# A change to a kernel

A Trainium2 kernel in raw Bass. Each change is traced through the code before it is run; then its result is given, and at the end why.

## The inputs

From the reference program:

~~~python
kernel_name = 'mk_xattn_ffn_d4_seqx_r8_3784f4'
~~~

The reference program's inputs, by name, type and shape:

~~~text
x: float32 [8, 256, 128]
ctx_1024: float32 [8, 512, 128]
fside_BxS2_0: float32 [8, 512]
mask_Bx1xSxS2_ik0: int32 [8, 1, 256, 512]
mask_BxS2_bf1: bool [8, 512]
L0_ffn_router_w: float32 [16, 128]
L0_ffn_router_b: float32 [16]
L0_ffn_w1: float32 [512, 128]
L0_ffn_b1: float32 [512]
L0_ffn_w2: float32 [128, 512]
L0_ffn_b2: float32 [128]
L1_xattn_Wv: float32 [128, 128]
L1_xattn_Wk: float32 [128, 128]
L1_xattn_Wq: float32 [128, 128]
L1_xattn_Wo: float32 [128, 128]
L1_xattn_bo: float32 [128]
L1_ffn_norm1_w: float32 [128]
L1_ffn_w1: float32 [512, 128]
L1_ffn_act_scale: float32 [1]
L1_ffn_act_bias: float32 [1]
L1_ffn_norm2_w: float32 [512]
L1_ffn_w2: float32 [128, 512]
L2_xattn_Wq: float32 [1024, 128]
L2_xattn_Wkv: float32 [2048, 128]
L2_xattn_Wout: float32 [128, 1024]
L2_xattn_b_out: float32 [128]
L2_ffn_wqkv: float32 [2, 128, 1536]
L2_ffn_q_scale: float32 [2, 64]
L2_ffn_k_scale: float32 [2, 64]
L2_ffn_wo: float32 [2, 512, 128]
L2_ffn_ln_g: float32 [2, 128]
L2_ffn_ln_b: float32 [2, 128]
L2_ffn_w1: float32 [2, 128, 682]
L2_ffn_b1: float32 [2, 682]
L2_ffn_w2: float32 [2, 341, 128]
L2_ffn_b2: float32 [2, 128]
L3_xattn_wq: float32 [128, 128]
L3_xattn_bq: float32 [128]
L3_xattn_wk: float32 [128, 128]
L3_xattn_bk: float32 [128]
L3_xattn_wv: float32 [128, 128]
L3_xattn_bv: float32 [128]
L3_xattn_wo: float32 [128, 128]
L3_xattn_bo: float32 [128]
L3_ffn_clip_x: float32 [1]
L3_ffn_clip_down: float32 [1]
L3_ffn_w_gate: float32 [352, 128]
L3_ffn_w_up: float32 [352, 128]
L3_ffn_w_down: float32 [128, 352]
~~~

## The kernel

This version passes the check below. Parts that the changes do not touch are left out, as marked.

~~~python
import numpy as np
import concourse.bass as bass
from concourse import mybir
from contextlib import ExitStack
F32 = mybir.dt.float32
BF16 = mybir.dt.bfloat16
I32 = mybir.dt.int32
U8 = mybir.dt.uint8
ACT = mybir.ActivationFunctionType
ALU = mybir.AluOpType
AX = mybir.AxisListType
P = 128
B = 8
D = 128
S = 256
KV = 512
TPB = S // P
CPB = KV // P
# ... lines 19 to 21 left out
HEADS = 16
# ... lines 23 to 26 left out
        self.sem = ctx.enter_context(nc.semaphore(name))
        self.before = 0
    def after(self, n):
        return self.sem, n + self.before
# ... lines 31 to 37 left out
    def index(self, u, m):
        return (self.lead + u * self.per + m) % len(self.banks)
    def bank(self, u, m):
        return self.banks[self.index(u, m)]
# ... lines 42 to 44 left out
    def full(self, i, u, m):
        s, n = self.at(i, u, m)
        return self.filled[s].after(n + 1)
# ... lines 48 to 52 left out
    def drains(self, u, m):
        return self.drained[self.index(u, m)].sem
# ... lines 55 to 79 left out
        self.unit_copied = [sig("even_unit_copied"), sig("odd_unit_copied")]
        self.scores_ready = sig("scores_ready")
        self.max_ready = sig("max_ready")
        self.probs_ready = sig("probs_ready")
        self.turned = sig("turned")
        self.turned_copied = sig("turned_copied")
        self.pv_done = sig("pv_done")
        self.pv_copied = sig("pv_copied")
        self.sums_inverted = sig("sums_inverted")
        self.inv_step = sig("inv_step")
        self.inv_split = sig("inv_split")
# ... lines 91 to 94 left out
        self.passed = sig("passed")
# ... lines 96 to 101 left out
        self.unshifted = sig("unshifted")
        self.rotated = sig("rotated")
# ... lines 104 to 116 left out
        self.zeroed = sig("zeroed")
        self.h_moved = sig("h_moved")
# ... lines 119 to 162 left out
    at = at_bf = 0
# ... lines 164 to 203 left out
        self.halves = [range(w * tiles // 2, (w + 1) * tiles // 2) for w in range(2)]
# ... lines 205 to 238 left out
        sb = lambda name, shape, dt=F32: sbuf(m, ctx, f"{name}_l0x", shape, dt)
        norm = Norm(m, ctx, NT, "l0x", buffers=1)
        ctxT = sb("ctxT", [P, (B + 1) * KV])
        rows = sb("rows", [P, (B + 1) * CPB, D])
        xnT = sb("xnT", [P, (B + 2) * S])
        xs = [sb(f"xs{u}", [P, S]) for u in range(2)]
        nmax, sums, inv = sb("nmax", [P, 2, TPB]), sb("sums", [P, 2, TPB]), sb("inv", [P, 2, TPB])
        probs = [sb(f"probs{j}", [P, KV]) for j in range(TPB)]
        pT = [sb(f"pT{j}", [P, CPB, P]) for j in range(TPB)]
        TURNS = NT // 4
        ring = Ring([psum(m, ctx, f"ring{n}_l0x", [P, 512]) for n in range(2)], m.filled, m.drained, 0, lead=TURNS)
        first = lambda f: (0, 0, f - ring.lead)
        s_ps = [psum(m, ctx, f"s_ps{j}_l0x", [P, KV]) for j in range(TPB)]
        t_ps = [psum(m, ctx, f"t_ps{j}_l0x", [P, KV]) for j in range(TPB)]
# ... lines 253 to 316 left out
                def scores(i, u, j):
                    b = 2 * i + u
                    if j == 0:
                        pe.wait_ge(*m.h_moved.after(b + 1))
                    pe.matmul(s_ps[j][:], xs[u][:, j * P:(j + 1) * P], ctxT[:, bass.ds(b * KV, KV)], start=True, stop=True)\
                        .then_inc(m.scores_ready.sem, 1)
# ... lines 323 to 349 left out
def turn_all(m, pe, act, ring, first, src, dst, at0=0):
    for f in range(NT // 4):
        at = first(at0 + f)
# ... lines 353 to 361 left out
def l0_block_ffn(m):
    nc, d, x, k = m.nc, m.dram, m.x, m.consts
    NB, TOP, HC = 16, 4, 4
    LOW, CHOSEN = -3.0e38, 3.0e38
    T, BT = B * S, 512
    STEPS, TS = T // BT, BT // P
    with ExitStack() as ctx:
        sb = lambda name, shape, dt=F32: sbuf(m, ctx, f"{name}_l0f", shape, dt)
# ... lines 370 to 378 left out
        hT = sb("hT", [P, HC, T])
# ... lines 380 to 382 left out
        CHOICE = STEPS * HC
        SPREAD = CHOICE + 2
        ring = Ring([psum(m, ctx, f"ring{n}_l0f", [P, BT]) for n in range(4)], m.filled, m.drained, HC // 2, lead=TURNS + 1)
# ... lines 386 to 510 left out
def head_attention(m, tag, hd, wq, wk, wv, wo, bo, bq=None, bk=None, bv=None, mask=None, key_mask=None, key_bias=None):
    nc, d, x, k = m.nc, m.dram, m.x, m.consts
    small = hd == D // HEADS
    G = 4 if small else 2
    NG = HEADS // G
# ... lines 516 to 518 left out
    VF = 1 if small else CPB * VW // 512
    UNITS = HEADS * TPB
# ... lines 521 to 525 left out
    DEEP, RING = (4, 2) if small else (2, 4)
    LAST, SUMS, SPREAD = 0, 1, 2
    OUT = SPREAD + NG // 2
    Q = OUT + 1
    K = Q + (0 if small else HEADS * S // 512)
    V = K + (1 if small else 0)
    GROUP = V + VF
    PER = GROUP + NG - 1
    after = {LAST: 2, SUMS: 3, OUT: 13} if small else {LAST: 1, SUMS: 2, OUT: 9}
# ... lines 535 to 538 left out
    order = sorted(range(PER), key=lambda f: (after[f], f < GROUP, f))
    in_halves = lambda f: f == LAST or f >= GROUP
    steps = [[(f, 1) for f in order if in_halves(f) and after[f] == n - 1] + [(f, 0) for f in order if after[f] == n] for n in range(UNITS)]
    due = [[f for f in order if after[f] + in_halves(f) == n] for n in range(UNITS)]
    assert max(after[f] for f in range(Q, V)) < UNITS - DEEP and max(after[f] for f in range(GROUP)) < UNITS - 1
    with ExitStack() as ctx:
        norm = Norm(m, ctx, NT, tag, buffers=1)
        sb = lambda name, shape, dt=F32: sbuf(m, ctx, f"{name}_{tag}", shape, dt)
# ... lines 547 to 554 left out
        nmax = sb("nmax", [P, 2, UNITS])
        sums = sb("sums", [P, 2, TPB, HEADS])
        inv = sb("inv", [P, TPB * HEADS])
        inv_rest, nothing = sb("inv_rest", [P, TPB * HEADS]), sb("nothing", [P, TPB * HEADS])
        inv_parts = sb("inv_parts", [P, TPB, 3, HEADS], BF16)
        invT = sb("invT", [P, S], BF16)
        probs = [sb(f"probs{n}", [P, KV]) for n in range(2 * DEEP)]
        minus_s = [sb(f"minus_s{n}", [P, KV]) for n in range(2 * DEEP)]
        pT = [sb(f"pT{n}", [P, G, CPB, S]) for n in range(2)]
        o = [sb(f"o{u}", [P, NG, S]) for u in range(2)]
        padded, first_zeros, later_zeros, zeros = [], [], [], [o[1][:], xnT[:, B * S:], nothing[:], invT[:]]
        if small:
            PAIR = HEADS // 2
# ... lines 568 to 602 left out
        ring = Ring([psum(m, ctx, f"ring{n}_{tag}", [P, 512]) for n in range(RING)], m.filled, m.drained, PER,
                    lead=TURNS + (TURNS if small else 0) + GROUP - Q)
        T0 = 1 if small else 0
        s_ps = [psum(m, ctx, f"s_ps{n}_{tag}", [P, KV]) for n in range(DEEP)]
        t_ps = [psum(m, ctx, f"t_ps{n}_{tag}", [P, KV]) for n in range(2)]
# ... lines 608 to 611 left out
        turn = lambda i, u, f: (i, u, order.index(f))
        prepared = lambda f: first(0) if small and f == K else (0, 0, f - GROUP)
        last_turn = lambda i, u: (i - 1 + u, 1 - u)
        ahead = lambda i, u, n: (i, u, n) if n < UNITS else (i + u, 1 - u, n - UNITS)
# ... lines 616 to 625 left out
        with nc.Block() as block:
# ... lines 627 to 780 left out
                def drain(i, u, f, at, unused=False):
                    if unused and V <= f:
                        dve.wait_ge(*ring.full(*at))
                        dve.sem_inc(ring.drains(*at[1:]), 1)
                        return
                    if SPREAD <= f < OUT:
                        if f == SPREAD:
                            dve.wait_ge(*(ring.empty(*turn(i, u, LAST)) if i is not PAIRS else ring.empty(PAIRS, 0, LAST)))
                        dve.wait_ge(*ring.full(*at))
                        g = 2 * (f - SPREAD)
                        og = o[1 - u][:, g:g + 2, :].rearrange("p g t -> p (g t)")
                        dve.tensor_tensor(og, ring.bank(*at[1:])[:], og, ALU.mult).then_inc(ring.drains(*at[1:]), 1)
                    if f == OUT:
                        dve.wait_ge(*ring.full(*at))
                        rows = m.x_padded[:, bass.ds(TPB * (2 * i + u), TPB), :]
                        dve.tensor_tensor(rows, ring.bank(*at[1:])[:, 0:TPB * D].rearrange("p (t d) -> p t d", d=D), rows, ALU.add)\
                            .then_inc(ring.drains(*at[1:]), 1)
                    if V <= f < GROUP:
                        dve.wait_ge(*ring.full(*at))
                        if small:
                            to = v[1 - u][:].rearrange("p c (h w) -> p (c h) w", w=W)[:, :, 0:hd]
                            dve.tensor_copy(to, ring.bank(*at[1:])[:].rearrange("p (n e) -> p n e", e=hd)).then_inc(ring.drains(*at[1:]), 1)
                        else:
                            c, half = divmod(f - V, VW // 512)
                            dve.tensor_copy(v[1 - u][:, c, cols512(half)], ring.bank(*at[1:])[:]).then_inc(ring.drains(*at[1:]), 1)
# ... lines 806 to 856 left out
            def _(act):
                def drain(i, u, f, at, unused=False):
                    if unused and f < V:
                        act.wait_ge(*ring.full(*at))
                        act.sem_inc(ring.drains(*at[1:]), 1)
                        return
                    if in_halves(f):
                        act.wait_ge(*ring.full(*at))
                        to = o[1 - u][:, NG - 1, :] if f == LAST else o[u][:, f - GROUP, :]
                        act.activation(to, ring.bank(*at[1:])[:, 0:S], ACT.Copy).then_inc(ring.drains(*at[1:]), 1)
                    if f == SUMS:
                        act.wait_ge(*ring.full(*at))
                        act.activation(invT[0:3 * HEADS, :], ring.bank(*at[1:])[0:3 * HEADS, 0:S], ACT.Copy).then_inc(ring.drains(*at[1:]), 1)
                    if Q <= f < K:
                        act.wait_ge(*ring.full(*at))
                        h = 2 * (f - Q)
                        act.activation(q[1 - u][:, h:h + 2, :].rearrange("p h s -> p (h s)"), ring.bank(*at[1:])[:], ACT.Copy)\
                            .then_inc(ring.drains(*at[1:]), 1)
                    if K <= f < V:
                        act.wait_ge(*ring.full(*at))
                        to = k_all[:]
                        if bk is None:
                            act.activation(to, ring.bank(*at[1:])[:], ACT.Copy).then_inc(ring.drains(*at[1:]), 1)
                        else:
                            act.activation(to, ring.bank(*at[1:])[:], ACT.Identity, bias=bk_s[:, 0:1]).then_inc(ring.drains(*at[1:]), 1)
# ... lines 882 to 893 left out
                if small:
                    act.wait_ge(*m.ready_made.after(1))
                    for f in range(TURNS):
# ... lines 897 to 901 left out
                        else:
                            act.activation(q_all[:, cols512(f)], ring.bank(*at[1:])[:], ACT.Identity, bias=bq_s[:, 0:1],
                                           scale=hd ** -0.5).then_inc(ring.drains(*at[1:]), 1)
                for f in range(V if small else Q, GROUP):
                    drain(-1, 1, f, prepared(f))
                def exponential(i, u, n):
                    h, j = divmod(n, TPB)
                    act.wait_ge(*m.max_ready.after(UNITS * (2 * i + u) + n + 1))
                    act.activation(probs[n % (2 * DEEP)][:], minus_s[n % (2 * DEEP)][:], ACT.Exp, bias=nmax[:, u, n:n + 1], scale=-1.0,
                                   accum_out=sums[:, u, j, h:h + 1]).then_inc(m.probs_ready.sem, 1)
# ... lines 912 to 934 left out
            def _(pe):
# ... lines 936 to 1005 left out
                def scores(i, u, n):
                    h, j = divmod(n, TPB)
                    out = s_ps[n % DEEP][:]
                    if small and n == 0:
                        pe.wait_ge(*m.stacked[u].after(16 * NSTACK * (i + 1)))
                    pe.matmul(out, q[u][:, h, j * P:(j + 1) * P], kT[u][:, h // 2, :] if small else ctxT[u][:], start=True, stop=True)\
                        .then_inc(m.scores_ready.sem, 1)
# ... lines 1013 to 1092 left out
def pair_attention(m, tag, wq, wk, wv, wo, bo, bq=None, bk=None, bv=None, mask=None, mask_t=None, key_bias=None):
    nc, d, x, k = m.nc, m.dram, m.x, m.consts
    HD, PP = D // HEADS, HEADS // 2
    T = B * PP
    LEAD = 7
    NST, NV = 3, 2
# ... lines 1099 to 1105 left out
    XT, Q, K, V, MX, OT, ONT, OUT = range(8)
# ... lines 1107 to 1120 left out
    with ExitStack() as ctx:
        sb = lambda name, shape, dt=F32: sbuf(m, ctx, f"{name}_{tag}", shape, dt)
# ... lines 1123 to 1130 left out
        kT = [sb(f"kT{u}", [P, PP, KV], BF16) for u in range(NST)]
# ... lines 1132 to 1135 left out
        nmax = [sb(f"nmax{u}", [P, TPB, 2, 4]) for u in range(2)]
# ... lines 1137 to 1139 left out
        pT = [sb(f"pT{u}", [P, 2, CPB, S]) for u in range(4)]
# ... lines 1141 to 1154 left out
        s_ps = [psum(m, ctx, f"s_ps{n}_{tag}", [P, KV]) for n in range(2)]
# ... lines 1156 to 1177 left out
        with nc.Block() as block:
# ... lines 1179 to 1275 left out
            def _(pool):
# ... lines 1277 to 1306 left out
                def split_max(b, half):
# ... lines 1308 to 1313 left out
                    nothing = zero[:, 0:TPB * 8].rearrange("p (t w n) -> p t w n", t=TPB, w=2)
# ... lines 1315 to 1330 left out
                order = []
# ... lines 1332 to 1343 left out
            def _(dve):
# ... lines 1345 to 1352 left out
                def scale(b):
# ... lines 1354 to 1373 left out
                def normalise(b, j):
                    heads = misc[:].rearrange("p (h w) -> p h w", w=32)
                    dve.wait_ge(*is_filled(OT, b, j))
                    dve.reciprocal(inv[:, j, :], heads[:, :, HD]).then_inc(m.sums_inverted.sem, 1)
                    dve.wait_ge(*m.sums_inverted.after(TPB * b + j + 1))
                    dve.tensor_tensor(on[:, j, :].rearrange("p (h e) -> p h e", e=HD), heads[:, :, 0:HD],
                                      inv[:, j, :].unsqueeze(2).to_broadcast([P, HEADS, HD]), ALU.mult).then_inc(m.misc_drained.sem, 1)
# ... lines 1381 to 1423 left out
            def _(act):
# ... lines 1425 to 1436 left out
                def drain(job, b, half):
# ... lines 1438 to 1495 left out
            def _(pe):
# ... lines 1497 to 1553 left out
                def scores(t, j):
                    b, p = divmod(t, PP)
                    if p == 0 and j == 0:
                        pe.wait_ge(*landed(m.stack_landed, b, STACKED))
                    for w in range(2):
                        if 2 * t + j >= 1:
                            pe.wait_ge(*m.s_drained[w].after(2 * t + j))
                        rows = slice(64 * w, 64 * w + R1)
                        pe.matmul(s_ps[w][:], q[b % NST][rows, p, j * P:(j + 1) * P], kT[b % NST][rows, p, :], start=True, stop=True)\
                            .then_inc(m.s_filled[w].sem, 1)
# ... lines 1564 to 1629 left out
def l1_bit_ffn(m):
    nc, d, x, k = m.nc, m.dram, m.x, m.consts
    H = 512
    HC = H // P
    STEPS = 4
    TS = NT // STEPS
    EPS_NORM, EPS_Q, QMAX = 1e-8, 1e-5, 127.0
    with ExitStack() as ctx:
        sb = lambda name, shape, dt=F32: sbuf(m, ctx, f"{name}_l1f", shape, dt)
# ... lines 1639 to 1653 left out
        t_ps = [psum(m, ctx, f"t_ps{j}_l1f", [P, 512]) for j in range(2)]
# ... lines 1655 to 1665 left out
        with nc.Block() as block:
# ... lines 1667 to 1750 left out
            def _(act):
# ... lines 1752 to 1759 left out
                def square_hidden(i):
                    act.wait_ge(*m.scales_ready.after(1))
                    for j in range(TS):
                        act.wait_ge(*m.scores_ready.after(TS * i + j + 1))
                        act.sem_inc(m.passed.sem, 1)
                        act.activation(h[:, bass.ds(TS * i + j, 1), :].rearrange("p t n -> p (t n)"), h_ps[j][:], ACT.Relu,
                                       scale=cc[0][:, bass.ds(TS * i + j, 1)]).then_inc(m.act_step.sem, 1)
# ... lines 1767 to 1775 left out
                    for j in range(TS):
                        act.activation(junk[:, j, :], h[:, bass.ds(TS * i + j, 1), :].rearrange("p t n -> p (t n)"), ACT.Square,
                                       accum_out=ss[1][:, bass.ds(TS * i + j, 1)]).then_inc(m.squares_summed.sem, 1)
# ... lines 1779 to 1835 left out
        at = first(w)
        bank = ring.bank(*at[1:])[:].rearrange("p (t e) -> p t e", e=half)
# ... lines 1838 to 1845 left out
def local_attention(m, layer):
    nc, d, x, k = m.nc, m.dram, m.x, m.consts
    NH, HD = 8, 64
    INNER = NH * HD
    NG = NH // 2
    BAND = 3 * P
    TILES = (slice(0, P), slice(P, BAND))
    DEEP, RING = 2, 4
    QK = 0
    TURN = QK + 2 * TPB
    V = TURN + 2 * TPB
    LAST = V + TPB
    SUMS = LAST + 1
    SPREAD = SUMS + 1
# ... lines 1860 to 1871 stand in the diff
    with ExitStack() as ctx:
        sb = lambda name, shape, dt=F32: sbuf(m, ctx, f"{name}_l2a{layer}", shape, dt)
        wqkv = sb("wqkv", [P, 3 * INNER])
        wo = sb("wo", [P, NG, D])
        scales = sb("scales", [P, 2, HD])
        ta, tb = sb("ta", [P, 2, TPB, HD]), sb("tb", [P, 2, TPB, HD])
        hb = sb("hb", [P, NT, D])
        hT = sb("hT", [P, (B + 3) * S])
        hs = [sb(f"hs{u}", [P, S]) for u in range(2)]
        qk = sb("qk", [P, TPB, 2, NH, HD])
        sq = sb("sq", [P, TPB, 2 * INNER])
# ... lines 1883 to 1889 stand in the diff
        sums = sb("sums", [P, 2, TPB, NH])
        inv, inv_rest, nothing = [sb(n, [P, TPB * NH]) for n in ("inv", "inv_rest", "nothing")]
        inv_parts = sb("inv_parts", [P, TPB, 3, HEADS], BF16)
        invT = sb("invT", [P, S], BF16)
        minus_s = [sb(f"minus_s{n}", [P, BAND]) for n in range(2 * DEEP)]
        probs = [sb(f"probs{n}", [P, BAND]) for n in range(2 * DEEP)]
        pT = [sb(f"pT{n}", [P, 2, 3, P]) for n in range(2)]
        o = [sb(f"o{u}", [P, NG, S]) for u in range(2)]
        ring = Ring([psum(m, ctx, f"ring{n}_l2a{layer}", [P, 512]) for n in range(RING)], m.filled, m.drained, PER,
                    lead=SHIFTS + TURNS + len(AHEAD_OF_LOOP))
        s_ps = [psum(m, ctx, f"s_ps{n}_l2a{layer}", [P, 512]) for n in range(DEEP)]
        t_ps = [psum(m, ctx, f"t_ps{n}_l2a{layer}", [P, 512]) for n in range(2)]
        first = lambda f: (0, 0, f - ring.lead)
# ... lines 1903 to 1909 stand in the diff
            for hf in range(2):
                to, of = slice(32 * hf, 32 * hf + 32), slice(32 - 32 * hf, 64 - 32 * hf)
                eng.tensor_tensor(other[:, j, w, :, to], qk[:, j, w, :, of], tb[:, w, j, to].unsqueeze(1).to_broadcast([P, NH, 32]),
                                  ALU.mult).then_inc(m.rotated.sem, 1)
        with nc.Block() as block:
            @block.sync
            def _(sp):
                for dst, src in ((wqkv[:], d["L2_ffn_wqkv"][layer]),
                                 (wo[:], d["L2_ffn_wo"][layer].rearrange("(g p) n -> p g n", p=P)),
                                 (scales[:, 0, :], d["L2_ffn_q_scale"][layer].partition_broadcast(P)),
                                 (scales[:, 1, :], d["L2_ffn_k_scale"][layer].partition_broadcast(P))):
                    sp.dma_start(dst, src).then_inc(m.loaded.sem, 16)
# ... lines 1922 to 1934 stand in the diff
                    heads = lambda t: t[:].rearrange("p (t h) -> p t h", h=NH)
                    pool.wait_ge(*m.sums_inverted.after(b + 1))
                    pool.tensor_tensor(part(0), heads(inv), heads(nothing), ALU.add).then_inc(m.inv_step.sem, 1)
# ... lines 1938 to 1940 left out
                    pool.tensor_tensor(part(1), heads(inv_rest), heads(nothing), ALU.add).then_inc(m.inv_step.sem, 1)
                    pool.wait_ge(*m.inv_step.after(3 * b + 3))
                    pool.tensor_tensor(part(2), heads(inv_rest), part(1), ALU.subtract).then_inc(m.inv_split.sem, 1)
                def rotate(b, at):
                    for j in range(TPB):
                        if not (isinstance(b, int) and b == 0):
                            pool.wait_ge(*m.step.after(CHAIN * (b - 1) + 2 * TPB + j + 1))
                            pool.sem_inc(m.passed.sem, 1)
# ... lines 1949 to 1955 stand in the diff
                for b in range(2):
                    rotate(b, lambda f: prepared(b, f))
                def attend(i, u, left=2):
                    split_inv(2 * i + u)
                    if left >= 2:
                        rotate(2 * i + u + 2, lambda f: turn(i, u, f))
# ... lines 1962 to 1964 left out
                attend(PAIRS - 1, 0, left=1)
                attend(PAIRS - 1, 1, left=0)
                split_inv(B)
            @block.vector
            def _(dve):
                shift_tokens(m, None, dve, None, ring, first, hb)
                dve.wait_ge(*m.loaded.after(64))
                for w, (a, bb) in enumerate((("rot_qa", "rot_qb"), ("rot_ka", "rot_kb"))):
                    sc = lambda lo, n: scales[:, w, lo:lo + n].unsqueeze(1).to_broadcast([P, TPB, n])
                    fa = k[a].rearrange("p (t e) -> p t e", e=HD)
                    fb = k[bb].rearrange("p (t e) -> p t e", e=HD)
                    dve.tensor_tensor(ta[:, w], fa, sc(0, HD), ALU.mult).then_inc(m.ready_made.sem, 1)
                    dve.tensor_tensor(tb[:, w, :, 0:32], fb[:, :, 0:32], sc(32, 32), ALU.mult).then_inc(m.ready_made.sem, 1)
                    dve.tensor_tensor(tb[:, w, :, 32:64], fb[:, :, 32:64], sc(0, 32), ALU.mult).then_inc(m.ready_made.sem, 1)
# ... lines 1979 to 1985 stand in the diff
                    dve.tensor_reduce(ss[:, j, :], sq[:, j].rearrange("p (h e) -> p h e", e=HD), AX.X, ALU.add)\
                        .then_inc(m.step.sem, 1)
                    dve.wait_ge(*m.step.after(CHAIN * b + 2 * j + 1))
                    dve.tensor_scalar(ssc[:, j * 2 * NH:(j + 1) * 2 * NH], ss[:, j, :], 1e-24, None, ALU.max).then_inc(m.squares_ready.sem, 1)
                def own_part(b, j, at):
                    if not (isinstance(b, int) and b < 2):
                        dve.wait_ge(*ring.full(*at(TURN + 2 * j + 1)))
                    elif b > 0:
                        dve.wait_ge(*ring.full(*prepared(b - 1, TURN + 2 * j + 1)))
                    dve.wait_ge(*ring.empty(*at(QK + 2 * j + 1)))
                    dve.tensor_tensor(own[:, j], qk[:, j], ta[:, :, j, :].unsqueeze(2).to_broadcast([P, 2, NH, HD]), ALU.mult)\
                        .then_inc(m.step.sem, 1)
                def normalise(b, j):
                    if j == 0:
                        dve.wait_ge(*m.step.after(CHAIN * b + 2 * TPB))
                    if isinstance(b, int) and b == 0:
                        dve.wait_ge(*m.rotated.after(2 * TPB + 2 * (j + 1)))
                    else:
                        dve.wait_ge(*m.rotated.after(4 * TPB * b + 4 * (j + 1)))
                    flat = lambda t: t[:, j].rearrange("p w h e -> p (w h e)")
                    dve.tensor_tensor(flat(own), flat(own), flat(other), ALU.add).then_inc(m.step.sem, 1)
                    dve.wait_ge(*m.step.after(CHAIN * b + 2 * TPB + j + 1))
                    dve.wait_ge(*m.powers_ready.after(TPB * b + j + 1))
                    heads = own[:, j].rearrange("p w h e -> p (w h) e")
                    dve.tensor_tensor(heads, heads, rn[:, j * 2 * NH:(j + 1) * 2 * NH].unsqueeze(2).to_broadcast([P, 2 * NH, HD]),
                                      ALU.mult).then_inc(m.normed.sem, 1)
                def drain(i, u, f, at):
                    if SPREAD <= f < OUT:
                        if f == SPREAD:
                            dve.wait_ge(*(ring.empty(*turn(i, u, LAST)) if i is not PAIRS else ring.empty(PAIRS, 0, 0)))
                        dve.wait_ge(*ring.full(*at))
                        g = 2 * (f - SPREAD)
                        og = o[1 - u][:, g:g + 2, :].rearrange("p g t -> p (g t)")
                        dve.tensor_tensor(og, ring.bank(*at[1:])[:], og, ALU.mult).then_inc(ring.drains(*at[1:]), 1)
                    if f == OUT:
                        dve.wait_ge(*ring.full(*at))
                        rows = m.y_padded[:, bass.ds(TPB * (2 * i + u), TPB), :]
                        dve.tensor_tensor(rows, ring.bank(*at[1:])[:, 0:TPB * D].rearrange("p (t d) -> p t d", d=D), rows, ALU.add)\
                            .then_inc(ring.drains(*at[1:]), 1)
                def invert_sums(b, u):
                    dve.wait_ge(*m.probs_ready.after(TPB * NH * b))
                    dve.wait_ge(*m.inv_split.after(b))
                    dve.reciprocal(inv[:], sums[:, 1 - u].rearrange("p t h -> p (t h)")).then_inc(m.sums_inverted.sem, 1)
                for b in range(2):
                    at = lambda f: prepared(b, f)
                    for j in range(TPB):
                        sum_squares(b, j)
                        own_part(b, j, at)
                    if b == 0:
# ... lines 2035 to 2071 stand in the diff
                attend(PAIRS - 1, 0, left=1)
                attend(PAIRS - 1, 1, left=0)
                invert_sums(B, 0)
                for n, f in enumerate(range(LAST, GROUP)):
                    drain(PAIRS, 0, f, (PAIRS, 0, n))
            @block.scalar
            def _(act):
                shift_tokens(m, None, None, act, ring, first, hb)
                def square(b, j, at):
                    for w in range(2):
                        act.wait_ge(*ring.empty(*at(QK + 2 * j + w)))
                    act.activation(sq[:, j], qk[:, j].rearrange("p w h e -> p (w h e)"), ACT.Square).then_inc(m.h_squared.sem, 1)
                def drain(i, u, f, at, unused=False):
                    if unused:
                        act.wait_ge(*ring.full(*at))
                        act.sem_inc(ring.drains(*at[1:]), 1)
                        return
                    if QK <= f < TURN:
                        j, w = divmod(f - QK, 2)
                        act.wait_ge(*ring.full(*at))
                        act.activation(qk[:, j, w].rearrange("p h e -> p (h e)"), ring.bank(*at[1:])[:], ACT.Copy)\
                            .then_inc(ring.drains(*at[1:]), 1)
# ... lines 2094 to 2102 stand in the diff
                        act.activation(kT[1 - u][:, :, j * P:(j + 1) * P], ring.bank(*at[1:])[:].rearrange("p (g t) -> p g t", t=P), ACT.Copy)\
                            .then_inc(ring.drains(*at[1:]), 1)
                    if V <= f < LAST:
                        act.wait_ge(*ring.full(*at))
                        act.activation(v[1 - u][:, f - V, :], ring.bank(*at[1:])[:], ACT.Copy).then_inc(ring.drains(*at[1:]), 1)
                    if f == SUMS:
                        act.wait_ge(*ring.full(*at))
                        act.activation(invT[0:3 * HEADS, :], ring.bank(*at[1:])[0:3 * HEADS, 0:S], ACT.Copy).then_inc(ring.drains(*at[1:]), 1)
                    if f == LAST or f >= GROUP:
                        act.wait_ge(*ring.full(*at))
                        to = o[1 - u][:, NG - 1, :] if f == LAST else o[u][:, f - GROUP, :]
                        act.activation(to, ring.bank(*at[1:])[:, 0:S], ACT.Copy).then_inc(ring.drains(*at[1:]), 1)
                for f in range(TURNS):
# ... lines 2116 to 2122 stand in the diff
                    act.activation(hs[b % 2][:], hT[:, b * S:(b + 1) * S], ACT.Copy).then_inc(m.h_moved.sem, 1)
                for b, f in AHEAD_OF_LOOP:
# ... lines 2125 to 2147 stand in the diff
                    act.sem_inc(m.passed.sem, 1)
                    act.activation(hs[1 - u][:], hT[:, bass.ds((b + 3) * S, S)], ACT.Copy).then_inc(m.h_moved.sem, 1)
                with act.Fori(0, PAIRS - 1) as i:
                    for u in range(2):
                        attend(i, u)
                attend(PAIRS - 1, 0, left=1)
                attend(PAIRS - 1, 1, left=0)
                for n, f in enumerate(range(LAST, GROUP)):
                    drain(PAIRS, 0, f, (PAIRS, 0, n))
            @block.tensor
            def _(pe):
                shift_tokens(m, pe, None, None, ring, first, hb)
                pe.wait_ge(*m.unshifted.after(1))
                for f in range(SHIFTS):
                    pe.wait_ge(*ring.empty(*first(f)))
                for f in range(TURNS):
                    at = first(SHIFTS + f)
                    pe.wait_ge(*ring.free(*at))
                    for j in range(4):
                        ins = pe.transpose(ring.bank(*at[1:])[:, j * P:(j + 1) * P], hb[:, 4 * f + j, :], k["ident"])
                    ins.then_inc(ring.fills(*at[1:]), 1)
# ... lines 2169 to 2175 stand in the diff
                    if unused:
                        pe.wait_ge(*ring.free(*at))
                        pe.sem_inc(ring.fills(*at[1:]), 1)
                        return
                    if f < TURN:
                        j, w = divmod(f - QK, 2)
                        if prepares is None and f == QK:
                            pe.wait_ge(*m.h_moved.after(b + 2))
                        pe.wait_ge(*ring.free(*at))
                        tokens = hs[u][:, j * P:(j + 1) * P] if prepares is None else hT[:, (TPB * prepares + j) * P:(TPB * prepares + j + 1) * P]
# ... lines 2186 to 2204 left out
                    elif SPREAD <= f < OUT:
                        if f == SPREAD:
                            pe.wait_ge(*(ring.empty(*turn(i, u, SUMS)) if i is not PAIRS else ring.empty(PAIRS, 0, SUMS - LAST)))
                        pe.wait_ge(*ring.free(*at))
                        for t in range(2):
                            g = 2 * (f - SPREAD) + t
                            ins = pe.matmul(bank[:, t * S:(t + 1) * S], k["spread2_bf"][:, g * P:(g + 1) * P], invT[:], start=True, stop=True)
                    elif f == OUT:
                        pe.wait_ge(*ring.free(*at))
                        pe.wait_ge(*(ring.empty(*turn(i, u, OUT - 1)) if i is not PAIRS else ring.empty(PAIRS, 0, OUT - 1 - LAST)))
                        for j in range(TPB):
                            for g in range(NG):
                                ins = pe.matmul(bank[:, j * D:(j + 1) * D], o[1 - u][:, g, j * P:(j + 1) * P], wo[:, g, :], start=(g == 0),
# ... lines 2218 to 2224 stand in the diff
                                rows = slice(HD * hh, HD * (hh + 1))
                                vc = v[of][:, c, (2 * g + hh) * HD:(2 * g + hh + 1) * HD]
                                if c == 0:
                                    ins = pe.matmul(bank[rows, 0:S], vc, pT[g % 2][:, hh, 0:2, :].rearrange("p c t -> p (c t)"),
                                                    start=True, stop=False)
# ... lines 2230 to 2262 stand in the diff
                with pe.Fori(0, PAIRS - 1) as i:
                    for u in range(2):
                        attend(i, u)
                attend(PAIRS - 1, 0, left=1)
                attend(PAIRS - 1, 1, left=0)
                for n, f in enumerate(range(LAST, GROUP)):
# ... lines 2269 to 2278 stand in the diff
    HID = int(D * 4 * 2 / 3)
    ROWS = [min(P, HID - c * P) for c in range(-(-HID // P))]
    NC = len(ROWS)
    T, BT = B * S, 512
    NB, TB = T // BT, BT // P
    with ExitStack() as ctx:
        sb = lambda name, shape, dt=F32: sbuf(m, ctx, f"{name}_l2f{layer}", shape, dt)
# ... lines 2286 to 2293 left out
        hT = sb("hT", [P, T])
# ... lines 2295 to 2298 left out
        ring = Ring([psum(m, ctx, f"ring{n}_l2f{layer}", [P, BT]) for n in range(2 * NC)], m.filled, m.drained, NC,
                    lead=SHIFTS + TURNS)
# ... lines 2301 to 2304 left out
        with nc.Block() as block:
# ... lines 2306 to 2346 left out
            def _(act):
                shift_tokens(m, None, None, act, ring, first, hb)
                act.wait_ge(*m.loaded.after(16 * NLOAD))
                for f in range(TURNS):
                    at = first(SHIFTS + f)
                    act.wait_ge(*ring.full(*at))
                    act.activation(hT[:, f * BT:(f + 1) * BT], ring.bank(*at[1:])[:], ACT.Identity, bias=lb[:, 0:1],
                                   scale=lg[:, 0:1]).then_inc(ring.drains(*at[1:]), 1)
# ... lines 2355 to 2429 left out
def l3_quantised_ffn(m):
    nc, d, x, k = m.nc, m.dram, m.x, m.consts
    I = 352
    ROWS = [min(P, I - c * P) for c in range(-(-I // P))]
    NC, LAST = len(ROWS), ROWS[-1]
    QMAX = 127.0
    T = B * S
    BT = 512
    NB, TB = T // BT, BT // P
    with ExitStack() as ctx:
        sb = lambda name, shape, dt=F32: sbuf(m, ctx, f"{name}_l3f", shape, dt)
# ... lines 2441 to 2449 left out
        top, peak, scale = sb("top", [P, 2]), sb("peak", [1, 2]), sb("scale", [P, 2])
# ... lines 2451 to 2453 left out
        hT, hq = sb("hT", [P, NC, T]), sb("hq", [P, NC, T], BF16)
# ... lines 2455 to 2459 left out
        with nc.Block() as block:
# ... lines 2461 to 2504 left out
                dve.tensor_scalar(diag[:], k["ident"], dscale[:], None, ALU.mult).then_inc(m.ready_made.sem, 1)
# ... lines 2506 to 2581 left out
            def _(pe):
# ... lines 2583 to 2595 left out
                    pe.transpose(max_banks[n][0:1, 0:P], top[:, n:n + 1], k["ident"]).then_inc(m.max_turned.sem, 1)
# ... lines 2597 to 2607 left out
                with pe.Fori(0, NB) as n:
                    for c, r in enumerate(ROWS):
                        if c == 0:
                            pe.wait_ge(*m.hidden_ready.after(NC * n))
                        cols = bass.ds(n * BT, BT)
# ... lines 2613 to 2652 left out
def shape_constants():
# ... lines 2654 to 2677 left out
    scale = (base[None, :] ** power[:, None]).astype(f)
    scale = np.concatenate([scale, scale], -1)
# ... lines 2680 to 2685 left out
    band = []
# ... lines 2687 to 2730 left out
~~~

## The check

Each version is built for the chip and then run in the instruction-level simulator with its race detector on. The run must end, and the outputs must be finite and agree with the reference within bounds. A version can fail by a data race, a semaphore race, a deadlock, NaN or inf, wrong values, a read of memory that it has not written, or a refusal by the build. The simulator fills memory that was never written with NaN and refuses most reads of bytes that still belong to an earlier tile.

## Change 1, to the kernel above

~~~diff
--- before.py
+++ after.py
@@ -1860,12 +1860,12 @@
     OUT = SPREAD + NG // 2
     GROUP = OUT + 1
     PER = GROUP + NG - 1
-    after = {QK: 1, QK + 1: 1, QK + 2: 2, QK + 3: 2, LAST: 1, SUMS: 2, TURN: 1, TURN + 1: 3, TURN + 2: 3, TURN + 3: 4, SPREAD: 5,
-             SPREAD + 1: 5, V: 4, V + 1: 6, OUT: 6}
-    after.update({GROUP + g: 2 * g + 3 for g in range(NG - 1)})
-    SQUARED, SUMMED, OWN = (1, 4), (2, 6), (4, 6)
-    order = sorted(range(PER), key=lambda f: (after[f], f < GROUP, f))
-    due = [[f for f in order if after[f] == n] for n in range(NH)]
+    STEPS = NH // 2
+    when = {QK: 0, QK + 1: 0, QK + 2: 0, QK + 3: 1, LAST: 0, SUMS: 0, TURN: 1, TURN + 1: 1, TURN + 2: 1, TURN + 3: 1, SPREAD: 1,
+            SPREAD + 1: 1, V: 2, V + 1: 2, OUT: 3}
+    when.update({GROUP + g: g + 1 for g in range(NG - 1)})
+    order = sorted(range(PER), key=lambda f: (when[f], f < GROUP, f))
+    due = [[f for f in order if when[f] == s] for s in range(STEPS)]
     SHIFTS, TURNS = 2, NT // 4
     AHEAD_OF_LOOP = [(0, f) for f in range(LAST)] + [(1, f) for f in range(QK, TURN)]
     CHAIN = 3 * TPB
@@ -1883,7 +1883,7 @@
         ss = sb("ss", [P, TPB, 2 * NH])
         ssc, rn = sb("ssc", [P, TPB * 2 * NH]), sb("rn", [P, TPB * 2 * NH])
         own, other = sb("own", [P, TPB, 2, NH, HD]), sb("other", [P, TPB, 2, NH, HD])
-        q = [sb(f"q{u}", [P, NH, S]) for u in range(2)]
+        q = [sb(f"q{u}", [P, NG, S]) for u in range(2)]
         kT = [sb(f"kT{u}", [P, NG, S]) for u in range(2)]
         v = [sb(f"v{u}", [P, TPB, INNER]) for u in range(2)]
         nmax = sb("nmax", [P, 2, NH * TPB])
@@ -1903,7 +1903,7 @@
         prepared = lambda b, f: first(SHIFTS + TURNS + AHEAD_OF_LOOP.index((b, f)))
         turn = lambda i, u, f: (i, u, order.index(f))
         last_turn = lambda i, u: (i - 1 + u, 1 - u)
-        ahead = lambda i, u, n: (i, u, n) if n < NH else (i + u, 1 - u, n - NH)
+        ahead = lambda i, u, g: (i, u, g) if g < STEPS else (i + u, 1 - u, g - STEPS)
         def group_before(i, u, g):
             return turn(i, u, GROUP + g - 2) if g >= 2 else turn(i, u, LAST) if g == 1 else turn(*last_turn(i, u), GROUP + NG + g - 2)
         def other_half(eng, j, w):
@@ -1922,13 +1922,13 @@
                 sp.wait_ge(*m.loaded.after(64))
             @block.gpsimd
             def _(pool):
-                zeros = [hT[:, B * S:], o[1][:], nothing[:], inv_parts[:], invT[:]] + [t[:] for t in q]
+                zeros = [hT[:, B * S:], o[1][:], nothing[:], inv_parts[:], invT[:]]
                 for t in zeros:
                     pool.memset(t, 0.0).then_inc(m.zeroed.sem, 1)
                 pool.memset(sums[:, 1], 1.0).then_inc(m.zeroed.sem, 1)
                 pool.wait_ge(*m.ready_made.after(6))
                 pool.sem_inc(m.passed.sem, 1)
-                pool.wait_ge(*m.zeroed.after(8))
+                pool.wait_ge(*m.zeroed.after(6))
                 pool.sem_inc(m.passed.sem, 1)
                 def split_inv(b):
                     part = lambda r: inv_parts[:, :, r, 0:NH]
@@ -1949,7 +1949,6 @@
                         for w in range(1 if isinstance(b, int) and b == 0 else 2):
                             pool.wait_ge(*ring.empty(*at(QK + 2 * j + w)))
                             other_half(pool, j, w)
-                    for j in range(TPB):
                         cols = slice(j * 2 * NH, (j + 1) * 2 * NH)
                         pool.wait_ge(*m.squares_ready.after(TPB * b + j + 1))
                         pool.tensor_tensor(rn[:, cols], ssc[:, cols], k["minus_half"][:, 0:2 * NH], ALU.pow).then_inc(m.powers_ready.sem, 1)
@@ -1979,7 +1978,7 @@
                 dve.wait_ge(*m.ready_made.after(6))
                 dve.memset(v[1][:], 0.0).then_inc(m.ready_made.sem, 1)
                 dve.memset(pT[(NG - 1) % 2][:], 0.0).then_inc(m.ready_made.sem, 1)
-                dve.wait_ge(*m.zeroed.after(8))
+                dve.wait_ge(*m.zeroed.after(6))
                 dve.sem_inc(m.passed.sem, 1)
                 def sum_squares(b, j):
                     dve.wait_ge(*m.h_squared.after(TPB * b + j + 1))
@@ -2035,37 +2034,42 @@
                         for j in range(TPB):
                             other_half(dve, j, 1)
                             normalise(b, j)
-                def maxima(i, u, n):
-                    dve.wait_ge(*m.scores_ready.after(NH * (2 * i + u) + n + 1))
-                    dve.sem_inc(m.passed.sem, 1)
-                    for j, cols in enumerate(TILES):
-                        dve.tensor_tensor_reduce(out=minus_s[n % (2 * DEEP)][:, cols], in0=s_ps[n % DEEP][:, cols], in1=k["band"][:, cols],
-                                                 scale=-1.0, scalar=3e38, op0=ALU.add, op1=ALU.min,
-                                                 accum_out=nmax[:, u, TPB * n + j:TPB * n + j + 1]).then_inc(m.max_ready.sem, 1)
-                for n in range(DEEP):
-                    maxima(0, 0, n)
+                def maxima(i, u, g):
+                    for n in (2 * g, 2 * g + 1):
+                        dve.wait_ge(*m.scores_ready.after(NH * (2 * i + u) + n + 1))
+                        dve.sem_inc(m.passed.sem, 1)
+                        for j, cols in enumerate(TILES):
+                            dve.tensor_tensor_reduce(out=minus_s[n % (2 * DEEP)][:, cols], in0=s_ps[n % DEEP][:, cols], in1=k["band"][:, cols],
+                                                     scale=-1.0, scalar=3e38, op0=ALU.add, op1=ALU.min,
+                                                     accum_out=nmax[:, u, TPB * n + j:TPB * n + j + 1]).then_inc(m.max_ready.sem, 1)
+                maxima(0, 0, 0)
+                normalise(1, 0)
                 def attend(i, u, left=2):
                     b = 2 * i + u
                     at = lambda f: turn(i, u, f)
-                    for n in range(DEEP, NH + DEEP):
-                        c = n - DEEP
-                        if n < NH or left >= 1:
-                            maxima(*ahead(i, u, n))
-                        if c % 2 == 0:
-                            dve.wait_ge(*ring.full(*group_before(i, u, c // 2)))
-                        dve.wait_ge(*m.turned.after(NH * b + c + 1))
-                        dve.tensor_copy(pT[c // 2 % 2][:, c % 2].rearrange("p c t -> p (c t)"), t_ps[c % 2][:, 0:BAND])\
-                            .then_inc(m.turned_copied.sem, 1)
-                        if c in SUMMED and left >= 2:
-                            sum_squares(b + 2, SUMMED.index(c))
-                        for f in due[c]:
-                            drain(i, u, f, turn(i, u, f))
-                        if c == 0:
+                    for s in range(STEPS):
+                        if s == 0:
                             invert_sums(b, u)
-                        if c < TPB and left >= 1:
-                            normalise(b + 1, c)
-                        if c in OWN and left >= 2:
-                            own_part(b + 2, OWN.index(c), at)
+                        if s + 1 < STEPS or left >= 1:
+                            maxima(*ahead(i, u, s + 1))
+                        dve.wait_ge(*ring.full(*group_before(i, u, s)))
+                        dve.wait_ge(*m.turned.after(NH * b + 2 * s + 1))
+                        dve.tensor_copy(pT[s % 2][:, 0].rearrange("p c t -> p (c t)"), t_ps[0][:, 0:BAND]).then_inc(m.unit_copied[0].sem, 1)
+                        if s == 0 and left >= 1:
+                            normalise(b + 1, 1)
+                        if s == 1 and left >= 2:
+                            sum_squares(b + 2, 0)
+                            own_part(b + 2, 0, at)
+                        if s == 2:
+                            for f in range(SPREAD, OUT):
+                                drain(i, u, f, turn(i, u, f))
+                            if left >= 2:
+                                sum_squares(b + 2, 1)
+                        if s == 3:
+                            if left >= 2:
+                                own_part(b + 2, 1, at)
+                                normalise(b + 2, 0)
+                            drain(i, u, OUT, turn(i, u, OUT))
                 with dve.Fori(0, PAIRS - 1) as i:
                     for u in range(2):
                         attend(i, u)
@@ -2094,9 +2098,8 @@
                     if TURN <= f < V and (f - TURN) % 2 == 0:
                         cols = slice((f - TURN) // 2 * P, ((f - TURN) // 2 + 1) * P)
                         act.wait_ge(*ring.full(*at))
-                        bank = ring.bank(*at[1:])[:].rearrange("p (g t) -> p g t", t=P)
-                        act.activation(q[1 - u][0:HD, 0:NH:2, cols], bank[0:HD], ACT.Copy)
-                        act.activation(q[1 - u][HD:P, 1:NH:2, cols], bank[HD:P], ACT.Copy).then_inc(ring.drains(*at[1:]), 1)
+                        act.activation(q[1 - u][:, :, cols], ring.bank(*at[1:])[:].rearrange("p (g t) -> p g t", t=P), ACT.Copy)\
+                            .then_inc(ring.drains(*at[1:]), 1)
                     if TURN <= f < V and (f - TURN) % 2:
                         j = (f - TURN) // 2
                         act.wait_ge(*ring.full(*at))
@@ -2116,7 +2119,7 @@
                     at = first(SHIFTS + f)
                     act.wait_ge(*ring.full(*at))
                     act.activation(hT[:, f * 512:(f + 1) * 512], ring.bank(*at[1:])[:], ACT.Copy).then_inc(ring.drains(*at[1:]), 1)
-                act.wait_ge(*m.zeroed.after(8))
+                act.wait_ge(*m.zeroed.after(6))
                 for f in range(TURNS):
                     act.wait_ge(*ring.empty(*first(SHIFTS + f)))
                 for b in (1, 2):
@@ -2125,23 +2128,28 @@
                     drain(-1, 1, f, prepared(b, f))
                     if f in (QK + 1, QK + 3):
                         square(b, (f - QK) // 2, lambda f: prepared(b, f))
-                def exponentials(i, u, n):
-                    for j, cols in enumerate(TILES):
-                        act.wait_ge(*m.max_ready.after(TPB * (NH * (2 * i + u) + n) + j + 1))
-                        act.activation(probs[n % (2 * DEEP)][:, cols], minus_s[n % (2 * DEEP)][:, cols], ACT.Exp,
-                                       bias=nmax[:, u, TPB * n + j:TPB * n + j + 1], scale=-1.0,
-                                       accum_out=sums[:, u, j, n:n + 1]).then_inc(m.probs_ready.sem, 1)
-                for n in range(DEEP):
-                    exponentials(0, 0, n)
+                def exponentials(i, u, g):
+                    for n in (2 * g, 2 * g + 1):
+                        for j, cols in enumerate(TILES):
+                            act.wait_ge(*m.max_ready.after(TPB * (NH * (2 * i + u) + n) + j + 1))
+                            act.activation(probs[n % (2 * DEEP)][:, cols], minus_s[n % (2 * DEEP)][:, cols], ACT.Exp,
+                                           bias=nmax[:, u, TPB * n + j:TPB * n + j + 1], scale=-1.0,
+                                           accum_out=sums[:, u, j, n:n + 1]).then_inc(m.probs_ready.sem, 1)
+                exponentials(0, 0, 0)
                 def attend(i, u, left=2):
                     b = 2 * i + u
-                    for n in range(DEEP, NH + DEEP):
-                        if n < NH or left >= 1:
-                            exponentials(*ahead(i, u, n))
-                        for f in due[n - DEEP]:
+                    for s in range(STEPS):
+                        act.wait_ge(*ring.full(*group_before(i, u, s)))
+                        act.wait_ge(*m.turned.after(NH * b + 2 * s + 2))
+                        act.activation(pT[s % 2][:, 1].rearrange("p c t -> p (c t)"), t_ps[1][:, 0:BAND], ACT.Copy).then_inc(m.unit_copied[1].sem, 1)
+                        if s + 1 < STEPS or left >= 1:
+                            exponentials(*ahead(i, u, s + 1))
+                        for f in due[s]:
+                            if f == QK + 2 and left >= 2:
+                                act.wait_ge(*m.rotated.after(4 * TPB * (b + 2)))
                             drain(i, u, f, turn(i, u, f), unused=f < (LAST, TURN, 0)[left])
-                        if n - DEEP in SQUARED and left >= 2:
-                            square(b + 2, SQUARED.index(n - DEEP), lambda f: turn(i, u, f))
+                            if f in (QK + 1, QK + 3) and left >= 2:
+                                square(b + 2, (f - QK) // 2, lambda f: turn(i, u, f))
                     if left == 0:
                         return
                     act.wait_ge(*ring.full(*turn(i, u, V + TPB - 1)))
@@ -2169,7 +2177,7 @@
                 pe.wait_ge(*m.loaded.after(64))
                 for f in range(TURNS):
                     pe.wait_ge(*ring.empty(*first(SHIFTS + f)))
-                pe.wait_ge(*m.zeroed.after(8))
+                pe.wait_ge(*m.zeroed.after(6))
                 def fill(i, u, f, at, prepares=None, unused=False):
                     b = 2 * i + u
                     bank = ring.bank(*at[1:])
@@ -2218,7 +2226,8 @@
                                                 stop=(g == NG - 1))
                     else:
                         of, g = (1 - u, NG - 1) if f == LAST else (u, f - GROUP)
-                        pe.wait_ge(*m.turned_copied.after(NH * b + (0 if f == LAST else 2 * (g + 1))))
+                        for copied in m.unit_copied:
+                            pe.wait_ge(*copied.after(STEPS * b + (0 if f == LAST else g + 1)))
                         pe.wait_ge(*ring.free(*at))
                         for c in range(TPB):
                             for hh in range(2):
@@ -2230,33 +2239,34 @@
                                 else:
                                     ins = pe.matmul(bank[rows, P:S], vc, pT[g % 2][:, hh, 2, :], start=False, stop=True)
                     ins.then_inc(ring.fills(*at[1:]), 1)
-                def scores(i, u, n):
-                    out = s_ps[n % DEEP]
-                    pe.matmul(out[:, 0:P], q[u][:, n, 0:P], kT[u][:, n // 2, 0:P], start=True, stop=True)
-                    pe.matmul(out[:, P:BAND], q[u][:, n, P:S], kT[u][:, n // 2, :], start=True, stop=True)\
-                        .then_inc(m.scores_ready.sem, 1)
+                def scores(i, u, g):
+                    halves = [(s_ps[hh], slice(HD * hh, HD * (hh + 1))) for hh in range(2)]
+                    for out, rows in halves:
+                        pe.matmul(out[:, 0:P], q[u][rows, g, 0:P], kT[u][rows, g, 0:P], start=True, stop=True)
+                    for out, rows in halves:
+                        pe.matmul(out[:, P:BAND], q[u][rows, g, P:S], kT[u][rows, g, :], start=True, stop=True).then_inc(m.scores_ready.sem, 1)
                 for b, f in AHEAD_OF_LOOP:
                     fill(-1, 1, f, prepared(b, f), prepares=b)
                 for f in range(TURN, LAST):
                     pe.wait_ge(*ring.empty(*prepared(0, f)))
-                for n in range(DEEP):
-                    scores(0, 0, n)
+                scores(0, 0, 0)
                 pe.wait_ge(*m.ready_made.after(8))
                 def attend(i, u, left=2):
                     b = 2 * i + u
-                    for n in range(NH):
-                        if n + DEEP == NH and left >= 1:
+                    for s in range(STEPS):
+                        if s + 1 == STEPS and left >= 1:
                             for f in range(TURN, V):
                                 pe.wait_ge(*ring.empty(*turn(i, u, f)))
-                        if n + DEEP < NH or left >= 1:
-                            pe.wait_ge(*m.max_ready.after(TPB * (NH * b + n + 1)))
-                            scores(*ahead(i, u, n + DEEP))
-                        pe.wait_ge(*m.probs_ready.after(TPB * (NH * b + n + 1)))
-                        pe.wait_ge(*m.turned_copied.after(NH * b + n - 1))
-                        for c in range(3):
-                            ins = pe.transpose(t_ps[n % 2][:, c * P:(c + 1) * P], probs[n % (2 * DEEP)][:, c * P:(c + 1) * P], k["ident"])
-                        ins.then_inc(m.turned.sem, 1)
-                        for f in due[n]:
+                        if s + 1 < STEPS or left >= 1:
+                            pe.wait_ge(*m.max_ready.after(TPB * (NH * b + 2 * s + 2)))
+                            scores(*ahead(i, u, s + 1))
+                        pe.wait_ge(*m.probs_ready.after(TPB * (NH * b + 2 * s + 2)))
+                        for n in (2 * s, 2 * s + 1):
+                            pe.wait_ge(*m.unit_copied[n % 2].after(STEPS * b + s))
+                            for c in range(3):
+                                ins = pe.transpose(t_ps[n % 2][:, c * P:(c + 1) * P], probs[n % (2 * DEEP)][:, c * P:(c + 1) * P], k["ident"])
+                            ins.then_inc(m.turned.sem, 1)
+                        for f in due[s]:
                             fill(i, u, f, turn(i, u, f), unused=f < (LAST, TURN, 0)[left])
                     for f in range(V, LAST):
                         pe.wait_ge(*ring.empty(*turn(i, u, f)))
@@ -2269,10 +2279,10 @@
                     fill(PAIRS, 0, f, (PAIRS, 0, n))
         ring.close(GROUP - LAST)
         for s, n in ((m.loaded, 64), (m.ready_made, 8), (m.step, CHAIN * B), (m.inv_step, 3 * (B + 1)),
-                     (m.inv_split, B + 1), (m.unshifted, 1), (m.zeroed, 8), (m.h_moved, B + 1),
+                     (m.inv_split, B + 1), (m.unshifted, 1), (m.zeroed, 6), (m.h_moved, B + 1),
                      (m.h_squared, TPB * B), (m.rotated, 4 * TPB * B), (m.squares_ready, TPB * B), (m.powers_ready, TPB * B),
                      (m.normed, TPB * B), (m.scores_ready, NH * B), (m.max_ready, TPB * NH * B),
-                     (m.probs_ready, TPB * NH * B), (m.turned, NH * B), (m.turned_copied, NH * B), (m.sums_inverted, B + 1)):
+                     (m.probs_ready, TPB * NH * B), (m.turned, NH * B), (m.unit_copied[0], STEPS * B), (m.unit_copied[1], STEPS * B), (m.sums_inverted, B + 1)):
             s.before += n
 def gelu_ffn(m, layer):
     nc, d, x, k = m.nc, m.dram, m.x, m.consts
~~~

### Trace

1. Hunks in order.
 - Tables: `after`, `SQUARED`, `SUMMED`, `OWN` become `STEPS`, `when`, `order`, `due`.
 - `q` shrinks to `[P, NG, S]`.
 - `ahead` counts steps.
 - Pool memsets drop `q`; `zeroed` 8 becomes 6 in every waiter and in the tally.
 - Pool `rotate`: the `rn` power moves inside the j loop.
 - DVE: pair `maxima`, copies only `t_ps[0]`, with reordered `sum_squares`, `own_part`, `normalise`, `invert_sums` and drains.
 - ACT: one `q` copy, copies `t_ps[1]`, pair exponentials, a new wait on `rotated`.
 - PE: `scores` contracts 64 rows; transposes in pairs; `unit_copied` replaces `turned_copied`.

2. Tables. NH=8, NG=4, TPB=2, so STEPS=4. QK is 0-3, TURN 4-7, V 8-9, LAST 10, SUMS 11, SPREAD 12-13, OUT 14, GROUP 15-17, PER 18. The order is QK,QK+1,QK+2,LAST,SUMS (0-4); GROUP,QK+3,TURN..TURN+3,SPREAD,SPREAD+1 (5-12); GROUP+1,V,V+1 (13-15); GROUP+2,OUT (16-17). That is 18 entries.

3. Is anything of `q` read that nobody writes now that the zeros are gone? `q[1 - u][:, :, cols]` copies 128 rows by 4 groups by 128 columns, and j=0,1 fill S. Scores read `q[u][rows, g, ...]` only. Five zeros plus `sums[:, 1]` give `zeroed` 6.

4. Is the 64-row matmul legal, and do its banks clash? Operands start at partition 0 or 64 on both sides. The Trainium skill's PSUM page makes two row tiles writing one bank at once an error; here rows 0:64 write `s_ps[0]` only and rows 64:128 write `s_ps[1]` only. Both matmuls into one bank use `start=True` on disjoint columns, and neither accumulates, so cleared bits cost nothing.

5. `s_ps` reuse. PE waits `max_ready` TPB*(NH*b+2s+2) before scores(s+1): at b=0, s=0 that is 4, two tiles of heads 0 and 1. Both banks have been read. Each bank's second matmul increments `scores_ready`, and PE matmuls complete in order, so DVE's count for head n names the right bank.

6. `minus_s` and `probs`, four slots. Does maxima(s+1) overwrite a slot ACT still reads? Head 2s+2 reuses head 2s-2. Scores(s+1) issues after PE's step s-1 wait on `probs_ready` for heads through 2s-1, so ACT has finished. `probs` of head 2s+2 is written after ACT waits `turned` NH*b+2s+2. Both are ordered.

7. `t_ps` and `pT`. Transposes wait `unit_copied[n % 2]` at 4b+s; DVE alone increments [0], ACT alone [1]. Both engines wait `group_before` before writing `pT[s % 2]`: step 0 needs the previous GROUP+2, step 1 LAST, step 2 GROUP, step 3 GROUP+1, each filled by PE a step earlier. At b=0 step 0 this falls at ring position 2-18+16+18 = 18, the prepared (1, QK+2), which is filled before the loop. PV waits both semaphores at 4b+g+1. ACT's first `pT[1]` write follows LAST, which follows `ready_made` 8 on PE, so the memset is ordered.

8. `step` counting: six per batch. The new order is reduce 0, own 0 (step 1), reduce 1 (step 2), own 1, normalise 0 (step 3), normalise 1 (next step 0). That is 1 through 6, matching waits 2j+1, 4 and 4+j+1. The prologue has batch 1 do its first four, then `normalise(1, 0)`, then `normalise(1, 1)` in the loop.

9. `qk` overwritten early? QK and QK+1 drain in ACT step 0 after exponentials(1), which needs maxima(b,1), behind DVE's earlier `own_part(b+1,1)` and `normalise(b+1,0)`; the latter waited `rotated` 8(b+1)+4, so Pool's j=0 reads ended. Pool's j=1 reads are not covered by that; the new `m.rotated.after(4 * TPB * (b + 2))` before QK+2 is 16 at b=0, exactly rotate(0)+rotate(1) with DVE's 4 for batch 0. Pool reaches it without anything from attend(b).

10. Can `rotated` be met by the wrong increments at the start? `normalise(0,1)` wants 8; rotate(1) increments only after `ring.empty` of prepared (1, QK), behind the batch 0 TURN fills in PE's order. The lines with the `normed` wait of those fills are left out; the change does not touch them.

11. `own`, `other`, `rn`, `ssc`. `own_part(b+2,j)` waits full of TURN+2j+1. Pool writes `other[j]` after step 6(b+1)+4+j+1, the add. Its `rn` write follows `squares_ready`, incremented by DVE after the previous multiply on `rn`. `ssc[j]` is rewritten after DVE waited `powers_ready` for the earlier batch. `sq[:, j]` has one reduce before its next square, ordered by maxima.

12. Ring deadlock, four banks. Positions 5-10 need 1-6, which ACT drains in steps 0 and 1; SPREAD at 11,12 needs 7,8, ACT again. Position 15 needs 11, drained by DVE in step 2 after `turned` of head 4, which PE signals before its step 2 fills. Position 16 needs 12, the same. The next LAST needs 17, OUT, drained at DVE step 3. DVE's step 1 `own_part` needs TURN+1 at position 8, free once SUMS is drained. SUMS needs `inv_split`, whose source `invert_sums` now opens DVE step 0 and waits only on past counts. Nothing closes a cycle.

13. `sums` halves: `invert_sums` reads 1-u; exponentials rewrite it in ACT step 3 after maxima that DVE runs later than the reciprocal. `o[1 - u]` is multiplied after LAST is empty, and OUT waits SPREAD+1 empty.

14. Tail. With left=1, QK jobs are unused and ACT releases them; `normalise(7,1)` runs at batch 6. With left=0 all of f<LAST is ACT's. The final LAST waits `unit_copied` 32 = STEPS*B, and the tally adds 32 to each.

15. Weighing: the riskiest new access is the early refill of `qk[:, 1]` beside Pool's rotation, closed by the `rotated` wait; next is the SPREAD drain moved to DVE step 2, closed by the transposes preceding the fills. No fault was found, and the forecast is a pass.

Verdict before the run: it passes the check (chance of passing: 83 in 100).

### Result

The version passed the check. It also gave the right result on a Trainium2 chip.

## Why change 1 passed

A near version failed with a data race:

~~~text
RaceCondition: Single-core race (core 0)
WRITE(qk_l2a0) without proper synchronization with prior op READ(qk_l2a0) which is Pool instruction #233, but this WRITE is only synchronized with Pool instructions through #232.
Prior Instruction I-10817 :  PL TensorTensor wait:S[bank2_drained]>=84 out=[dt.float32@other_l2a0_set+1024:[[2048, 128], [64, 8], [1, 32]]] in=[dt.float32@qk_l2a0_set+1056:[[2048, 128], [64, 8], [1, 32]], dt.float32@tb_l2a0_set+64:[[256, 128], [0, 8], [1, 32]]] op=AluOpType.mult  update:S[rotated]++1
[cut]
~~~

From that version to this one:

~~~diff
--- before.py
+++ after.py
@@ -2146,4 +2146,6 @@
                             exponentials(*ahead(i, u, s + 1))
                         for f in due[s]:
+                            if f == QK + 2 and left >= 2:
+                                act.wait_ge(*m.rotated.after(4 * TPB * (b + 2)))
                             drain(i, u, f, turn(i, u, f), unused=f < (LAST, TURN, 0)[left])
                             if f in (QK + 1, QK + 3) and left >= 2:
~~~

The place most likely to break is `qk[:, 1]`. In `attend(b)` ACT refills `qk` for batch b+2 while Pool's rotation of batch b+1 may still read it. The new table sets `QK + 2: 0`, so that refill comes in ACT's step 0. DVE's `normalise(b + 1, 1)`, whose `rotated` wait covers the j=1 reads, runs in DVE's step 0 only after `maxima` of step 1. ACT's `exponentials` therefore order it behind `normalise(b + 1, 0)` alone, which covers j=0.

The line that keeps it right is `act.wait_ge(*m.rotated.after(4 * TPB * (b + 2)))`, ahead of the QK+2 drain. Each batch gives eight increments, so the wait demands 8(b+2): every rotation through batch b+1.

The near version lacks only those two lines. Its message shows a Pool read at `qk_l2a0_set+1056`, writing `other_l2a0_set+1024`: j=1, w=0. The writing instruction is not named, but the only printed write of `qk[:, 1, 0]` is ACT's QK+2 drain, and the added wait stands right before it. Being synchronized only through #232 fits `normalise(b + 1, 0)`, whose `powers_ready` wait reaches the j=0 `pow`, the last Pool compute before the j=1 reads (only a `sem_inc` on `passed` stands between); the message does not say which instruction #232 is. The rule, that a write must be ordered behind an earlier read on another engine, is stated by the message.

The trace in hindsight. Step 9 decided it: it found that the j=0 reads end behind `normalise(b+1,0)`, that this does not cover Pool's j=1 reads, and that the new wait does. Its 16 at b=0 recounts as 4 Pool plus 4 DVE for batch 0, and 8 for batch 1. Its claim that Pool gets there without attend(b) also holds, since rotation of batch b+1 lies in attend(b-1) or the prologue.



Step 10 rested in part on left-out lines, the `normed` waits of the TURN fills. The passing result leaves no race seen there in the simulator, and the chip run gave the right values.

To carry over. When a schedule change moves the refill of a shared buffer to an earlier step, recount for each slice which wait still covers the other engine's last read; a wait that covers the first half need not cover the second.
